# A change to a kernel

A Trainium2 kernel in raw Bass. Each change is traced through the code before it is run; then its result is given, and at the end why.

## The inputs

From the reference program:

~~~python
kernel_name = 'mk_decoder_postln_d2_seqx_r4_89a94b'
~~~

The reference program's inputs, by name, type and shape:

~~~text
x: float32 [8, 256, 512]
ctx_2048: float32 [8, 256, 512]
L0_attn_w_qkv: float32 [1536, 512]
L0_attn_w_out: float32 [512, 512]
L0_xattn_Wq: float32 [512, 512]
L0_xattn_bq: float32 [512]
L0_xattn_Wkv: float32 [512, 1024]
L0_xattn_bkv: float32 [1024]
L0_xattn_Wp: float32 [512, 512]
L0_xattn_bp: float32 [512]
L0_ffn_W0: float32 [2048, 512]
L0_ffn_bias0: float32 [2048]
L0_ffn_W1: float32 [512, 2048]
L0_ffn_bias1: float32 [512]
L1_attn_W_in: float32 [512, 1024]
L1_attn_conv_w: float32 [512, 512, 4]
L1_attn_conv_b: float32 [512]
L1_attn_W_x: float32 [512, 160]
L1_attn_W_dt: float32 [128, 512]
L1_attn_b_dt: float32 [512]
L1_attn_A_log: float32 [512, 16]
L1_attn_D: float32 [512]
L1_attn_W_out: float32 [512, 512]
L1_xattn_Wq: float32 [512, 512]
L1_xattn_Wg: float32 [512, 512]
L1_xattn_bg: float32 [512]
L1_xattn_Wkv: float32 [1024, 512]
L1_xattn_Wo: float32 [512, 512]
L1_ffn_gate: float32 [8, 512]
L1_ffn_expert_bias: float32 [8]
L1_ffn_w1: float32 [8, 256, 512]
L1_ffn_w2: float32 [8, 512, 256]
L1_ffn_w3: float32 [8, 256, 512]
L1_ffn_shared_w1: float32 [256, 512]
L1_ffn_shared_w2: float32 [512, 256]
L1_ffn_shared_w3: float32 [256, 512]
~~~

## The kernel

This version passes the check below. Parts that the changes do not touch are left out, as marked.

~~~python
from contextlib import ExitStack
import concourse.bass as bass
from concourse import mybir
F32 = mybir.dt.float32
F16 = mybir.dt.float16
BF16 = mybir.dt.bfloat16
I16 = mybir.dt.int16
ALU = mybir.AluOpType
ACT = mybir.ActivationFunctionType
AX = mybir.AxisListType
P = 128
B, S, D = 8, 256, 512
T = B * S
TT = T // P
TB = S // P
KD = D // P
H, HD = 16, 32
HQ = P // HD
EPS = 1e-5
SCALE = 1.0 / float(HD) ** 0.5
# ... lines 21 to 23 left out
ONE = 1
class Chain:
    def __init__(self, eng, sem, per=0, turn=0):
        self.eng, self.sem, self.per, self.turn, self.n = eng, sem, per, turn, 0
    def __call__(self, ins):
        self.n += 1
        ins.then_inc(self.sem, 1)
        self.eng.wait_ge(self.sem, ONE + self.turn * self.per + self.n)
    def end(self):
        assert self.n == self.per, (self.n, self.per)
def normalise(v, chain, y, out, ln, n):
    for t in range(TB):
        ins = v.bn_stats(ln.stats[:, t, :], y[:, t, :])
    chain(ins)
    v.sem_inc(ln.stats_seen, 1)
    for t in range(TB):
        ins = v.bn_aggr(ln.moments[:, t, :], ln.stats[:, t, :])
    chain(ins)
    v.tensor_scalar(ln.shifted[:, :], ln.moments[:, :, 1], EPS, None, ALU.add).then_inc(ln.shifted_ready, 1)
    v.wait_ge(ln.rstd_ready, ONE + n + 1)
    for t in range(TB):
        ins = v.tensor_scalar(out[:, t, :], y[:, t, :], ln.moments[:, t, 0:1], ln.rstd[:, t:t + 1],
                              ALU.subtract, ALU.mult)
# ... lines 47 to 50 left out
class Norm:
    def __init__(self, p):
        self.stats = p.sb("stats", [P, TB, 6])
        self.moments = p.sb("moments", [P, TB, 2])
        self.shifted = p.sb("shifted", [P, TB])
        self.rstd = p.sb("rstd", [P, TB])
        self.minus_half = p.sb("minus_half", [P, TB])
        self.stats_seen = p.sem("stats_seen")
        self.half_set = p.sem("half_set")
        self.shifted_ready = p.sem("shifted_ready")
        self.rstd_ready = p.sem("rstd_ready")
# ... lines 62 to 65 left out
def each(col, n):
    return col.rearrange("p (h o) -> p h o", o=1).to_broadcast([P, col.shape[-1], n])
# ... lines 68 to 72 left out
def to_features(pe, dst, w, at, xT, tiles=KD):
# ... lines 74 to 78 left out
def to_tokens(pe, dst, xT, w, at=0, width=D, tiles=KD, first=True, last=True):
# ... lines 80 to 91 left out
def stream(sp, load, store, first_loaded=False):
# ... lines 93 to 102 left out
class Phase:
    def __init__(self, nc, name):
        self.nc, self.name, self.stack, self.sems = nc, name, ExitStack(), []
# ... lines 106 to 109 left out
    def clear(self):
        self.nc.all_engine_barrier()
        nums = sorted(s.num for s in self.sems)
# ... lines 113 to 119 left out
    def sb(self, name, shape, dt=F32):
        return self.stack.enter_context(self.nc.sbuf_tensor(f"{self.name}_{name}", shape, dt))
    def ps(self, name, shape, dt=F32):
        return self.stack.enter_context(self.nc.psum_tensor(f"{self.name}_{name}", shape, dt))
    def sem(self, name, start=ONE):
        self.sems.append(self.stack.enter_context(self.nc.semaphore(f"{self.name}_{name}")))
        if start:
            self.nc.gpsimd.sem_inc(self.sems[-1], start)
        return self.sems[-1]
# ... lines 129 to 137 left out
def self_attention(nc, A, x_in, x_out):
    with Phase(nc, "sa") as p:
# ... lines 140 to 149 left out
        prob = [p.sb(f"prob{s}", [P, HQ, 3, P]) for s in (0, 1)]
        probT = [p.sb(f"probT{s}", [P, HQ, P]) for s in range(3)]
        top = p.sb("top", [P, HQ, 2])
        neg = [p.sb(f"neg{s}", [P, HQ, 2]) for s in (0, 1)]
        total = [p.sb(f"total{s}", [P, HQ, 2]) for s in (0, 1)]
        inv = p.sb("inv", [P, HQ, 2])
# ... lines 156 to 160 left out
        wide = p.ps("wide", [P, TB, D])
        sc = p.ps("sc", [P, 3, D])
        tp = p.ps("tp", [P, HQ, P])
# ... lines 164 to 175 left out
        block = p.block()
        def steps(eng, step, after_first=False):
# ... lines 178 to 188 left out
        def _(sp):
            sp.dma_start(ident[:, :], A["ident"]).then_inc(consts, 16)
            sp.dma_start(x[:, :, :], tokens(x_in, 0)).then_inc(x_loaded, 16)
            sp.dma_start(w_qkv[:, :, :], tiled(A["w_qkvT"])).then_inc(w_loaded, 16)
            sp.dma_start(mask[:, :, :], A["window_mask"]).then_inc(consts, 16)
            sp.dma_start(w_out[:, :, :], tiled(A["w_outT"])).then_inc(wo_loaded, 16)
            def step(n, s, has_y, back, has_a):
                if has_y:
                    sp.wait_ge(y_done, ONE + n - 1)
                    sp.dma_start(y[:, :, :], tokens(x_in, n - 1)).then_inc(res_loaded, 16)
                if has_a and not (isinstance(n, int) and n + 2 >= B):
                    sp.wait_ge(xT_ps, ONE + n + 2)
                    sp.dma_start(x[:, :, :], tokens(x_in, n + 2)).then_inc(x_loaded, 16)
                if has_y:
                    sp.wait_ge(y_done, ONE + n)
                    sp.dma_start(tokens(x_out, n - 1), y_out[:, :, :]).then_inc(stored, 16)
            steps(sp, step)
            sp.wait_ge(stored, ONE + 16 * B)
        @block.gpsimd
        def _(g):
            inverse_roots(g, ln)
        @block.tensor
        def _(pe):
            def scores(n, s, r):
# ... lines 213 to 223 left out
            def step(n, s, has_y, back, has_a):
                def values(r, between):
                    between(0)
                    pe.wait_ge(normed, ONE + n * HQ + r + 1)
                    for part in range(3):
                        pe.wait_ge(tp_sb, ONE + (n * HQ + r) * 3 + part)
# ... lines 230 to 244 left out
                def output(i):
                    if not has_y:
                        return
                    t, first = i // 2, i % 2 == 0
# ... lines 249 to 256 left out
                def turn_input():
# ... lines 258 to 262 left out
                    transpose_tokens(pe, as_features(wide), x, ident).then_inc(xT_ps, 1)
# ... lines 264 to 314 left out
        def _(act):
            def exps(n, s, r):
                act.wait_ge(neg_ready, ONE + n * HQ + r + 1)
                if not (isinstance(n, int) and n * HQ + r < 2):
                    act.wait_ge(tp_ps, ONE + (n * HQ + r - 1) * 3)
                for j in range(HQ):
                    act.activation(prob[r % 2][:, j, 0, :], masked[r % 2][:, j, 0, :], ACT.Exp, scale=SCALE,
                                   bias=neg[r % 2][:, j, 0:1], accum_out=total[r % 2][:, j, 0:1])
                    ins = act.activation(prob[r % 2][:, j, 1:3, :].rearrange("p a b -> p (a b)"),
                                         masked[r % 2][:, j, 1:3, :].rearrange("p a b -> p (a b)"), ACT.Exp,
                                         scale=SCALE, bias=neg[r % 2][:, j, 1:2],
                                         accum_out=total[r % 2][:, j, 1:2])
                ins.then_inc(prob_ready, 1)
            def step(n, s, has_y, back, has_a):
                copy = lambda dst, src: act.activation(flat(dst[:, :, :]), flat(src[:, :, :]), ACT.Copy)
                for r in range(HQ):
                    ahead(n, s, r + 1, back, has_a, exps) if back else None
                    if r == 0 and has_a:
                        act.wait_ge(xT_ps, ONE + n + 2)
                        copy(xT, wide).then_inc(xT_sb, 1)
                    if r == 1 and has_a:
                        act.wait_ge(q_ps, ONE + n + 2)
                        copy(q[1 - s], wide).then_inc(q_sb, 1)
                    if r == 2 and has_a:
                        act.wait_ge(k_ps, ONE + n + 2)
                        copy(k[1 - s], wide).then_inc(k_sb, 1)
                    if r == 3 and has_a:
                        act.wait_ge(v_ps, ONE + n + 2)
                        copy(val[1 - s], wide).then_inc(v_sb, 1)
                if back:
                    act.wait_ge(oT_ps, ONE + (n + 1) * HQ)
                    act.wait_ge(y_ps, ONE + n)
                    copy(oT, oT_psum).then_inc(oT_sb, 1)
# ... lines 348 to 351 left out
        def _(v):
            v.wait_ge(consts, ONE + 32)
            def soften(n, s, r):
# ... lines 355 to 364 left out
                v.sem_inc(sc_read, 1)
# ... lines 366 to 370 left out
            def divide(n, s, r):
# ... lines 372 to 375 left out
                v.tensor_tensor(prob[r % 2][:, :, 1:3, :].rearrange("p j a c -> p j (a c)"),
                                prob[r % 2][:, :, 1:3, :].rearrange("p j a c -> p j (a c)"),
                                inv[:, :, 1:2].to_broadcast([P, HQ, S]), ALU.mult).then_inc(normed, 1)
            def copies(n, s, r):
                for part in range(3):
                    v.wait_ge(tp_ps, ONE + (n * HQ + r) * 3 + part + 1)
                    v.wait_ge(oT_ps, ONE + n * HQ + r)
                    v.tensor_copy(probT[part][:, :, :], tp[:, :, :]).then_inc(tp_sb, 1)
            def step(n, s, has_y, back, has_a):
                last = Chain(v, chain_y, 3, n - 1)
                for r in range(HQ):
# ... lines 387 to 390 left out
                    if r == 0 and has_y:
# ... lines 392 to 394 left out
                        v.sem_inc(y_read, 1)
# ... lines 396 to 408 left out
def quantise_rows(v, chain, ps, bias, raw, peak, scale, inverse, factor):
    heads = lambda a: a.rearrange("p t (h d) -> p (t h) d", d=HD)
# ... lines 411 to 419 left out
def cross_projections(nc, A, x_in, keep):
    MOVES = 1 + TB * H // 8
    with Phase(nc, "xp") as p:
# ... lines 423 to 432 left out
        scale = [p.sb(f"scale{i}", [P, TB * H]) for i in (0, 1)]
        inverse = p.sb("inverse", [P, TB * H])
        q_int = p.sb("q_int", [P, TB, D], BF16)
        qT = p.sb("qT", [P, KD, S], BF16)
        kT = p.sb("kT", [3 * HD, H, S], BF16)
# ... lines 438 to 445 left out
        wide = [p.ps(f"wide{s}", [P, TB, D]) for s in range(3)]
        vt_ps = [p.ps(f"vt_ps{s}", [P, TB, D], BF16) for s in (0, 1)]
# ... lines 448 to 455 left out
        q_int_ready = p.sem("q_int_ready"); moved = p.sem("moved"); move_read = p.sem("move_read"); kept = p.sem("kept"); sp_waited = p.sem("sp_waited")
        v_int_ready = p.sem("v_int_ready"); vt_ready = p.sem("vt_ready"); vt_read = p.sem("vt_read")
        chain_v = p.sem("chain_v"); chain_g = p.sem("chain_g"); waited = p.sem("waited"); tail = p.sem("tail")
        block = p.block()
# ... lines 460 to 468 left out
        def _(sp):
# ... lines 470 to 476 left out
            def load(pair, s):
                n = pair * 2 + s
                sp.wait_ge(xT_ps, ONE + pair * 2)
                sp.dma_start(x[s][:, :, :], tokens(x_in, n)).then_inc(x_loaded[s], 16)
                sp.wait_ge(v_ps, ONE + pair * 2)
                sp.dma_start(cT[s][:, :, :], tiled(A["ctxT"])[:, :, bass.ds(n * S, S)]).then_inc(c_loaded[s], 16)
            def keep_q_k(pair, s):
                n = pair * 2 + s
                sp.wait_ge(move_read, ONE + (n + 1) * MOVES)
                sp.sem_inc(sp_waited, 1)
                sp.dma_start(tiled(keep.qT)[:, :, bass.ds(n * S, S)], qT[:, :, :]).then_inc(kept, 16)
                sp.dma_start(keep.kT.rearrange("h r t -> r h t")[:, :, bass.ds(n * S, S)], kT[:, :, :]).then_inc(kept, 16)
# ... lines 489 to 491 left out
        def _(pe):
            pe.wait_ge(consts, ONE + 64)
            def move(n, s):
                for u in range(MOVES):
# ... lines 496 to 498 left out
                    if u == 0:
                        pe.wait_ge(q_int_ready, ONE + n + 1)
                        pe.wait_ge(keep.ident_b_ready, ONE + 1)
                        ins = transpose_tokens(pe, as_features(bank), q_int, keep.ident_b)
                    else:
                        if u == 1:
                            pe.wait_ge(k_split_ready, ONE + n + 1)
                        t, first = (u - 1) // 2, (u - 1) % 2 * 8
# ... lines 507 to 511 left out
            def step(n, s, has_move):
# ... lines 513 to 537 left out
                for m in range(KD):
                    for c in range(KD):
                        ins = pe.matmul(wide[0][:, :, :].rearrange("p t (a s) -> p (t a) s", s=S)[:, m, :],
# ... lines 541 to 544 left out
            move(B - 1, 1)
            pe.wait_ge(move_read, ONE + B * MOVES)
            pe.wait_ge(v_int_ready, ONE + 1)
            for i in range(TT // TB):
                if i >= 2:
                    pe.wait_ge(vt_read, ONE + i - 1)
                for t in range(TB):
                    for m in range(KD):
                        at = (i * TB + t) * P
                        ins = pe.transpose(vt_ps[i % 2][:, t, m * P:(m + 1) * P], vT_int[:, m, at:at + P],
                                           keep.ident_b[:, :])
                ins.then_inc(vt_ready, 1)
        @block.scalar
        def _(act):
            act.wait_ge(consts, ONE + 64)
            act.activation(keep.ident_b[:, :], keep.ident[:, :], ACT.Copy).then_inc(keep.ident_b_ready, 1)
            def move_out(n, s):
                act.wait_ge(kept, ONE + n * 32)
                for u in range(MOVES):
                    act.wait_ge(moved, ONE + n * MOVES + u + 1)
                    bank = vt_ps[(n_banks(s) + u) % 2]
                    if u == 0:
                        ins = act.activation(flat(qT[:, :, :]), flat(bank[:, :, :]), ACT.Copy)
                    else:
                        t, first = (u - 1) // 2, (u - 1) % 2 * 8
                        ins = act.activation(kT[:, first:first + 8, t * P:(t + 1) * P],
                                             flat(bank[:, :, :])[0:3 * HD, :].rearrange("p (h c) -> p h c", c=P), ACT.Copy)
                    ins.then_inc(move_read, 1)
            def step(n, s, has_move):
                act.wait_ge(xT_ps, ONE + n + 1)
                act.wait_ge(q_ps, ONE + n)
                act.activation(flat(xT[:, :, :]), flat(wide[0][:, :, :]), ACT.Copy).then_inc(xT_sb, 1)
                if has_move:
                    move_out(n - 1, 1 - s)
            steps(act, step)
            move_out(B - 1, 1)
# ... lines 581 to 587 stand in the diff
            v.wait_ge(consts, ONE + 64)
            with v.Fori(0, B // 2) as pair:
                for s in (0, 1):
                    n = pair * 2 + s
                    chain = Chain(v, chain_v, 5 + 6 + 1, n)
                    v.wait_ge(k_ps, ONE + n + 1)
                    v.wait_ge(k_int_ready, ONE + n)
                    v.wait_ge(k_split_ready, ONE + n)
                    quantise_rows(v, chain, wide[2], b_k[:, :], raw, peak, scale[0], inverse, 1.0)
                    v.sem_inc(k_raw, 1)
                    v.tensor_scalar(k_int[:, :, :], raw[:, :, :], ROUND, ROUND, ALU.add, ALU.subtract)\
                        .then_inc(k_int_ready, 1)
                    v.wait_ge(k_int_ready, ONE + n + 1)
                    v.wait_ge(q_ps, ONE + n + 1)
                    quantise_rows(v, chain, wide[1], b_q[:, :], raw, peak, scale[1], inverse, SCALE)
                    v.sem_inc(q_raw, 1)
                    v.wait_ge(moved, ONE + n * MOVES)
                    v.tensor_scalar(q_int[:, :, :], raw[:, :, :], ROUND, ROUND, ALU.add, ALU.subtract)\
                        .then_inc(q_int_ready, 1)
                    chain(v.tensor_scalar(keep.q_scale[:, bass.ds(n * TB, TB), :],
                                          scale[1][:, :].rearrange("p (t h) -> p t h", h=H), 1.0, None, ALU.mult))
                    v.wait_ge(v_ps, ONE + n + 1)
                    for m in range(KD):
                        ins = v.tensor_scalar(vT[:, m:m + 1, bass.ds(n * S, S)],
                                              wide[0][:, :, :].rearrange("p t (a s) -> p (t a) s", s=S)[:, m:m + 1, :],
                                              b_v[:, m:m + 1], None, ALU.add)
                    ins.then_inc(v_sb, 1)
                    v.wait_ge(v_sb, ONE + n + 1)
                    chain.end()
            end = Chain(v, tail)
            end(v.tensor_reduce(v_peak[:, :], vT[:, :, :], AX.X, ALU.max, apply_absolute_value=True))
            end(v.tensor_scalar(keep.v_scale[:, :], v_peak[:, :], 1.0 / 127.0, 1e-8, ALU.mult, ALU.max))
            end(v.reciprocal(v_inv[:, :], keep.v_scale[:, :]))
            for m in range(KD):
                ins = v.tensor_scalar(vT[:, m, :], vT[:, m, :], v_inv[:, m:m + 1], ROUND, ALU.mult, ALU.add)
            end(ins)
            v.tensor_scalar(vT_int[:, :, :], vT[:, :, :], ROUND, None, ALU.subtract).then_inc(v_int_ready, 1)
        @block.gpsimd
        def _(g):
            with g.Fori(0, B // 2) as pair:
                for s in (0, 1):
                    n = pair * 2 + s
                    chain = Chain(g, chain_g, 5, n)
                    part = lambda i: k_split[s][:, :, :, i, :].rearrange("p t h d -> p (t h) d")
                    heads = lambda a: a[:, :, :].rearrange("p t (h d) -> p (t h) d", d=HD)
                    g.wait_ge(k_int_ready, ONE + n + 1)
                    chain(g.tensor_tensor(heads(k_val), heads(k_int), scale[0][:, :].rearrange("p (h o) -> p h o", o=1)
                                          .to_broadcast([P, TB * H, HD]), ALU.mult))
                    g.wait_ge(moved, ONE + pair * 2 * MOVES)
                    g.sem_inc(waited, 1)
                    chain(g.tensor_scalar(part(0), heads(k_val), 1.0, None, ALU.mult))
                    chain(g.tensor_tensor(heads(k_rest), heads(k_val), part(0), ALU.subtract))
                    g.sem_inc(waited, 1)
                    chain(g.tensor_scalar(part(1), heads(k_rest), 1.0, None, ALU.mult))
# ... lines 642 to 700 stand in the diff
                for a in range(3):
                    rows = slice(a * HD, (a + 1) * HD)
                    sp.dma_start(qT[s][rows, :], keep.qT.rearrange("(h r) t -> h r t", r=HD)[bass.ds(h, 1), :, :]
# ... lines 704 to 855 stand in the diff
                g.tensor_copy(scale[s][:, :], keep.q_scale[:, :, bass.ds(h, 1)].rearrange("p t o -> p (t o)"))
                g.tensor_copy(v_head[s][:, :, :], keep.v_int[:, :, bass.ds(h * HD, HD)]).then_inc(v_ready, 1)
            def body(h, s):
                g.wait_ge(tile_done, ONE + h * TT)
                g.sem_inc(waited, 1)
                stage_v(h + 1, (s + 1) % SLOTS)
            stage_v(0, 0)
            body(0, 0)
            body(1, 1)
            body(2, 2)
            with g.Fori(1, (H - 1) // SLOTS) as turn:
                for j in range(SLOTS):
                    body(turn * SLOTS + j, j)
def cross_output(nc, A, x_in, x_out, keep):
    with Phase(nc, "xo") as p:
        w = p.sb("w", [P, KD, D])
        b = p.sb("b", [P, D])
        x = [p.sb(f"x{s}", [P, TB, D]) for s in (0, 1)]
        o = [p.sb(f"o{s}", [P, TB, D]) for s in (0, 1)]
        xb = p.sb("xb", [P, TB, D])
        oT = p.sb("oT", [P, KD, S])
        y = p.sb("y", [P, TB, D])
        y_out = [p.sb(f"y_out{s}", [P, TB, D]) for s in (0, 1)]
        ln = Norm(p)
        oT_psum = [p.ps(f"oT_psum{s}", [P, KD, S]) for s in (0, 1)]
        y_psum = [p.ps(f"y_psum{s}", [P, TB, D]) for s in (0, 1)]
        w_loaded = p.sem("w_loaded")
        x_loaded = [p.sem(f"x_loaded{s}") for s in (0, 1)]
        o_loaded = [p.sem(f"o_loaded{s}") for s in (0, 1)]
        stored = [p.sem(f"stored{s}") for s in (0, 1)]
        oT_ps = p.sem("oT_ps"); oT_sb = p.sem("oT_sb"); y_ps = p.sem("y_ps"); y_read = p.sem("y_read")
        xb_ready = p.sem("xb_ready"); y_done = p.sem("y_done"); chain_v = p.sem("chain_v")
        block = p.block()
        @block.sync
        def _(sp):
            sp.dma_start(w[:, :, :], tiled(A["L0_xattn_Wp"])).then_inc(w_loaded, 16)
            sp.dma_start(b[:, :], over_partitions(A["L0_xattn_bp"], D)).then_inc(w_loaded, 16)
            def load(pair, s):
                n = pair * 2 + s
                sp.wait_ge(oT_ps, ONE + pair * 2)
                sp.dma_start(o[s][:, :, :].rearrange("p t d -> p (t d)"),
                             keep.o[:, bass.ds(n * TB, TB), :].rearrange("p t d -> p (t d)")).then_inc(o_loaded[s], 16)
                sp.wait_ge(xb_ready, ONE + pair * 2)
                sp.dma_start(x[s][:, :, :], tokens(x_in, n)).then_inc(x_loaded[s], 16)
            def store(pair, s):
                sp.wait_ge(y_done, ONE + pair * 2 + s + 1)
                sp.dma_start(tokens(x_out, pair * 2 + s), y_out[s][:, :, :]).then_inc(stored[s], 16)
            stream(sp, load, store)
            for s in (0, 1):
                sp.wait_ge(stored[s], ONE + 16 * (B // 2))
        @block.gpsimd
        def _(g):
            g.memset(ln.minus_half[:, :], -0.5).then_inc(ln.half_set, 1)
            g.wait_ge(ln.half_set, ONE + 1)
            g.wait_ge(w_loaded, ONE + 32)
            with g.Fori(0, B // 2) as pair:
                for s in (0, 1):
                    n = pair * 2 + s
                    g.wait_ge(x_loaded[s], ONE + pair * 16 + 16)
                    g.wait_ge(y_read, ONE + n)
                    g.tensor_tensor(xb[:, :, :], x[s][:, :, :],
                                    b[:, :].rearrange("p (o d) -> p o d", o=1).to_broadcast([P, TB, D]), ALU.add)\
                        .then_inc(xb_ready, 1)
                    inverse_root(g, ln, n)
# ... lines 920 to 942 left out
        def _(act):
            with act.Fori(0, B // 2) as pair:
                for s in (0, 1):
                    n = pair * 2 + s
                    act.wait_ge(oT_ps, ONE + n + 1)
                    act.wait_ge(y_ps, ONE + n)
                    for m in range(KD):
                        ins = act.activation(oT[:, m, :], oT_psum[s][:, m, :], ACT.Copy, scale=keep.v_scale[:, m:m + 1])
                    ins.then_inc(oT_sb, 1)
        @block.vector
        def _(v):
            with v.Fori(0, B // 2) as pair:
                for s in (0, 1):
                    n = pair * 2 + s
                    chain = Chain(v, chain_v, 3, n)
                    v.wait_ge(y_done, ONE + n)
                    v.wait_ge(y_ps, ONE + n + 1)
                    v.wait_ge(xb_ready, ONE + n + 1)
                    chain(v.tensor_tensor(y[:, :, :], y_psum[s][:, :, :], xb[:, :, :], ALU.add))
                    v.sem_inc(y_read, 1)
                    v.wait_ge(stored[s], ONE + pair * 16)
                    normalise(v, chain, y, y_out[s], ln, n).then_inc(y_done, 1)
                    chain.end()
def cross_attention(nc, A, x_in, x_out):
    with Phase(nc, "xa") as keep:
        keep.ident = keep.sb("ident", [P, P])
        keep.ident_b = keep.sb("ident_b", [P, P], BF16)
        keep.qT = nc.dram_tensor("xa_qT", [D, T], BF16, kind="Internal").ap()
        keep.kT = nc.dram_tensor("xa_kT", [H, 3 * HD, T], BF16, kind="Internal").ap()
        keep.v_int = keep.sb("v_int", [P, TT, D], BF16)
        keep.q_scale = keep.sb("q_scale", [P, TT, H])
        keep.v_scale = keep.sb("v_scale", [P, KD])
        keep.ident_b_ready = keep.sem("ident_b_ready")
        cross_projections(nc, A, x_in, keep)
        keep.o = keep.sb("o", [P, TT, D])
        cross_heads(nc, keep)
        cross_output(nc, A, x_in, x_out, keep)
def gelu_ffn(nc, A, x_in, x_out):
# ... lines 981 to 983 left out
    with Phase(nc, "gf") as p:
# ... lines 985 to 1011 left out
        block = p.block()
        chunks = [(w0, A["W0T"], c) for c in range(KD)] + [(w1, A["W1T"], c) for c in range(KD)]
        def part(w, c, i):
# ... lines 1015 to 1022 left out
        def _(sp):
# ... lines 1024 to 1034 left out
            def load(pair, s):
                sp.wait_ge(x_free[s], ONE + pair)
                sp.dma_start(x[s][:, :, :], tokens(x_in, pair * 2 + s)).then_inc(x_loaded[s], 16)
# ... lines 1038 to 1044 left out
        def _(g):
            for i, (w, _, c) in enumerate(chunks):
                g.wait_ge(rest_ready, ONE + i + 1)
                g.tensor_scalar(part(w, c, 1), rest[i % 2][:, :], 1.0, None, ALU.mult).then_inc(mid_ready, 1)
            inverse_roots(g, ln)
# ... lines 1050 to 1085 left out
        def _(act):
            def top(i):
                w, _, c = chunks[i]
                act.wait_ge(w_loaded[i % 2], ONE + 16 * (i // 2) + 16)
                act.activation(part(w, c, 0), whole[i % 2][:, :], ACT.Copy).then_inc(top_ready, 1)
            def turned(n):
                act.wait_ge(xT_ps, ONE + n + 1)
                act.wait_ge(hid_ps, ONE + n * HALVES)
                act.activation(flat(xT[:, :, :]), flat(xT_psum[:, :, :]), ACT.Copy).then_inc(xT_sb, 1)
            def step(n, s, more):
                act.wait_ge(y_ps, ONE + n - s)
                for m in range(KF):
                    if m % 2 == 0:
                        act.wait_ge(hid_ps, ONE + n * HALVES + m // 2 + 1)
                    ins = act.activation(hid[s][:, m, :], hid_psum[m // 2 % 3][:, m % 2, :], ACT.Gelu,
                                         bias=b0[:, m:m + 1])
# ... lines 1102 to 1110 left out
        def _(v):
            def remainder(i):
# ... lines 1113 to 1116 left out
                v.tensor_tensor(rest[i % 2][:, :], whole[i % 2][:, :], part(w, c, 0), ALU.subtract).then_inc(rest_ready, 1)
            remainder(0)
            for i, (w, _, c) in enumerate(chunks):
# ... lines 1120 to 1123 left out
                v.tensor_tensor(part(w, c, 2), rest[i % 2][:, :], part(w, c, 1), ALU.subtract).then_inc(split, 1)
            with v.Fori(0, B // 2) as pair:
                for s in (0, 1):
# ... lines 1127 to 1130 left out
                    v.sem_inc(y_read, 1)
                    chain(v.tensor_tensor(y[:, :, :], x[s][:, :, :], e[:, :, :], ALU.add))
                    v.sem_inc(x_free[s], 1)
# ... lines 1134 to 1136 left out
def state_space(nc, A, x_in, x_out):
    N = 16
# ... lines 1139 to 1141 left out
    HALF = N // 2
    CHUNKS = 2 * KD
    with Phase(nc, "ss") as p:
# ... lines 1145 to 1171 left out
        part = [p.sb(f"part{s}", [P, 2, S]) for s in (0, 1)]
        total = p.sb("total", [P, S])
# ... lines 1174 to 1194 left out
        block = p.block()
# ... lines 1196 to 1207 left out
        def _(sp):
# ... lines 1209 to 1219 left out
            def step(n, s, has_y, back, has_a, has_b):
# ... lines 1221 to 1233 left out
                if has_a:
                    sp.wait_ge(bc_out, ONE + 16 * (n + 2))
                    sp.wait_ge(drive_ready, ONE + (n + 1) * CHUNKS)
                    sp.dma_start(flat(b_all[:, :, :]), slot[:, 0:N * S].to_broadcast([P, N * S])).then_inc(b_in, 16)
                    sp.wait_ge(weighted, ONE + (n + 1) * CHUNKS)
                    sp.dma_start(flat(c_all[:, :, :]), slot[:, N * S:2 * N * S].to_broadcast([P, N * S])).then_inc(c_in, 16)
# ... lines 1240 to 1301 left out
        def _(act):
            act.wait_ge(consts, ONE + 80)
            act.activation(flat(a[:, :, :]), flat(a[:, :, :]), ACT.Exp).then_inc(a_ready, 1)
            act.wait_ge(a_ready, ONE + 2)
            act.wait_ge(padded, ONE + 1)
            def step(n, s, has_y, back, has_a, has_b):
                def decays(k):
                    if not (isinstance(n, int) and n * CHUNKS + k < 2):
                        act.wait_ge(scanned, ONE + n * CHUNKS + k - 1)
                    for i in range(HALF):
                        ins = act.activation(decay[k % 2][:, i, 1:], delta[:, k // 2, 1:], ACT.Exp,
                                             scale=a[:, k // 2, (k % 2) * HALF + i:(k % 2) * HALF + i + 1])
# ... lines 1314 to 1318 left out
                if has_b:
                    act.wait_ge(xT_ps, ONE + n + 3)
                    act.wait_ge(gate_ps, ONE + n + 1)
                    act.activation(flat(xT[s][:, :, :]), flat(w1[:, :, :]), ACT.Copy).then_inc(xT_sb, 1)
                if back:
                    decays(2)
                if has_b:
                    act.wait_ge(xc_ps, ONE + n + 3)
                    act.wait_ge(conv_ps, ONE + n + 2)
                    act.activation(xc[:, :, PAD:], as_features(w1), ACT.Copy).then_inc(xc_sb, 1)
# ... lines 1329 to 1338 left out
                if has_a:
# ... lines 1340 to 1342 left out
                    act.activation(bc[:, :], small[0:2 * N, 1, :], ACT.Copy).then_inc(dbc_sb, 1)
# ... lines 1344 to 1351 left out
                if has_a:
                    act.wait_ge(abs_ready, ONE + n + 2)
                    act.activation(flat(soft[:, :, :]), flat(soft[:, :, :]), ACT.Exp, scale=-1.0).then_inc(exp_z, 1)
                    act.wait_ge(exp_z, ONE + n + 2)
                    act.activation(flat(soft[:, :, :]), flat(soft[:, :, :]), ACT.Ln, bias=1.0).then_inc(soft_ready, 1)
                if back:
                    act.wait_ge(y_ps, ONE + n)
                    act.activation(flat(xs_held[:, :, :]), flat(xs[s][:, :, :]), ACT.Copy).then_inc(held, 1)
            steps(act, step)
        @block.gpsimd
        def _(g):
            g.memset(ln.minus_half[:, :], -0.5).then_inc(ln.half_set, 1)
            g.wait_ge(ln.half_set, ONE + 1)
            def post(n, s, m):
# ... lines 1366 to 1370 left out
                g.tensor_tensor(total[:, :], part[m % 2][:, 0, :], part[m % 2][:, 1, :], ALU.add).then_inc(added, 1)
                g.tensor_scalar(skipped[:, :], u[s][:, m, :], skip[:, m:m + 1], None, ALU.mult).then_inc(added, 1)
                g.wait_ge(added, ONE + (n * KD + m) * 3 + 2)
                g.tensor_tensor(total[:, :], total[:, :], skipped[:, :], ALU.add).then_inc(added, 1)
                g.wait_ge(added, ONE + (n * KD + m) * 3 + 3)
                g.tensor_tensor(out[:, m, :], total[:, :], gate[s][:, m, :], ALU.mult).then_inc(m_done, 1)
            def step(n, s, has_y, back, has_a, has_b):
                def drive(k):
                    if not (isinstance(n, int) and n * CHUNKS + k < 2):
                        g.wait_ge(summed, ONE + n * CHUNKS + k - 1)
                    g.tensor_tensor(state[k % 2][:, :, :], spread(du[:, k // 2, :], HALF),
                                    b_all[:, (k % 2) * HALF:(k % 2 + 1) * HALF, :], ALU.mult).then_inc(drive_ready, 1)
# ... lines 1383 to 1404 left out
        def _(v):
# ... lines 1406 to 1411 left out
            v.tensor_scalar(flat(a[:, :, :]), flat(a[:, :, :]), -1.0, None, ALU.mult).then_inc(a_ready, 1)
            def step(n, s, has_y, back, has_a, has_b):
# ... lines 1414 to 1420 left out
                def chunk(k):
                    m, half = k // 2, k % 2
# ... lines 1423 to 1475 left out
def linear_attention(nc, A, x_in, x_out):
    SMALL = 1e-6
    with Phase(nc, "la") as p:
# ... lines 1479 to 1518 left out
        block = p.block()
# ... lines 1520 to 1527 left out
        def _(sp):
            sp.dma_start(ident[:, :], A["ident"]).then_inc(consts, 16)
            sp.dma_start(blocks[:, :], A["blocks"]).then_inc(consts, 16)
            sp.dma_start(block_sums[:, :], A["block_sums"]).then_inc(consts, 16)
            sp.dma_start(b_g[:, :], over_partitions(A["L1_xattn_bg"], D)).then_inc(consts, 16)
            sp.dma_start(w_kv[:, :, :], tiled(A["wkvT"])).then_inc(kv_loaded, 16)
            for tile, name in ((w_q, "wqT"), (w_g, "wgT"), (w_o, "woT")):
                sp.dma_start(tile[:, :, :], tiled(A[name])).then_inc(w_loaded, 16)
            def load(pair, s):
                n = pair * 2 + s
                sp.wait_ge(v_ps, ONE + pair * 2)
                sp.dma_start(cT[s][:, :, :], tiled(A["ctxT"])[:, :, bass.ds(n * S, S)]).then_inc(c_loaded[s], 16)
                sp.wait_ge(x_free[s], ONE + pair)
                sp.dma_start(x[s][:, :, :], tokens(x_in, n)).then_inc(x_loaded[s], 16)
            def store(pair, s):
                sp.wait_ge(y_done, ONE + pair * 2 + s + 1)
                sp.dma_start(tokens(x_out, pair * 2 + s), y_out[s][:, :, :]).then_inc(stored[s], 16)
            stream(sp, load, store)
            for s in (0, 1):
                sp.wait_ge(stored[s], ONE + 16 * (B // 2))
        @block.gpsimd
        def _(gp):
            inverse_roots(gp, ln)
# ... lines 1551 to 1667 left out
def experts(nc, A, x_in, x_out):
    E = 8
    HID = 256
    KH = HID // P
    with Phase(nc, "ex") as p:
# ... lines 1673 to 1679 left out
        bias = p.sb("bias", [P, E])
        order = p.sb("order", [P, E])
        ident = p.sb("ident", [P, P])
        ident_b = p.sb("ident_b", [P, P], BF16)
        x = [p.sb(f"x{s}", [P, TB, D]) for s in (0, 1)]
        xT = p.sb("xT", [P, KD, S])
        score = p.sb("score", [P, TB, E])
# ... lines 1687 to 1704 left out
        tp = [p.ps(f"tp{i}", [P, KD, S], BF16) for i in (0, 1)]
# ... lines 1706 to 1713 left out
        block = p.block()
# ... lines 1715 to 1722 left out
        def _(sp):
            sp.dma_start(ident[:, :], A["ident"]).then_inc(consts, 16)
            sp.dma_start(order[:, :], A["order"]).then_inc(consts, 16)
            sp.dma_start(bias[:, :], over_partitions(A["L1_ffn_expert_bias"], E)).then_inc(consts, 16)
            sp.dma_start(router[:, :, :], tiled(A["routerT"])).then_inc(consts, 16)
            for tile, name in ((s1, "s1T"), (s3, "s3T"), (s2, "s2T")):
                sp.dma_start(tile[:, :, :], tiled(A[name])).then_inc(s_loaded, 16)
            def load(pair, s):
                sp.wait_ge(x_free[s], ONE + pair)
                sp.dma_start(x[s][:, :, :], tokens(x_in, pair * 2 + s)).then_inc(x_loaded[s], 16)
            def store(pair, s):
                sp.wait_ge(y_done, ONE + pair * 2 + s + 1)
                sp.dma_start(tokens(x_out, pair * 2 + s), y_out[s][:, :, :]).then_inc(stored[s], 16)
            stream(sp, load, store)
            for s in (0, 1):
                sp.wait_ge(stored[s], ONE + 16 * (B // 2))
        @block.gpsimd
        def _(g):
            for tile, name in ((w1, "w1T"), (w3, "w3T"), (w2, "w2T")):
                g.dma_start(tile[:, :, :], tiled(A[name])).then_inc(e_loaded, 16)
            inverse_roots(g, ln)
            g.wait_ge(e_loaded, 48)
        @block.tensor
        def _(pe):
# ... lines 1747 to 1762 left out
            def step(n, s, more):
# ... lines 1764 to 1766 left out
                def turn(e):
# ... lines 1768 to 1903 left out
def layouts(i):
# ... lines 1905 to 1908 left out
    keep = np.stack([late, early, late], 1)
    return {
# ... lines 1911 to 1927 left out
        "order": np.tile(np.arange(8, 0, -1, dtype=np.float32), (P, 1)),
# ... lines 1929 to 1943 left out
~~~

## The check

Each version is built for the chip and then run in the instruction-level simulator with its race detector on. The run must end, and the outputs must be finite and agree with the reference within bounds. A version can fail by a data race, a semaphore race, a deadlock, NaN or inf, wrong values, a read of memory that it has not written, or a refusal by the build. The simulator fills memory that was never written with NaN and refuses most reads of bytes that still belong to an earlier tile. The race detector takes semaphore waits and drains, with what follows from them, as order. Queue order serves between TensorE's matmuls and transposes, except in the row-tile case below; on another engine it does not order a compute instruction's write after an earlier compute instruction's read, whatever the distance. It also counts as data races, when nothing orders them, two engines on one PSUM bank and 32-partition quadrant, reads included; two matmuls from different row tiles of one tiling mode into one bank and quadrant; and two Pool instructions in which different Q7 cores both read or both write the same 16 partitions, the cores being counted from each operand's start partition. A wait on an engine's compute instruction covers its earlier compute instructions. Most reads of SBUF or PSUM bytes last written under another tensor's name are refused, padding included.

## Change 1, to the kernel above

~~~diff
--- before.py
+++ after.py
@@ -581,7 +581,8 @@
             for i in range(TT // TB):
                 act.wait_ge(vt_ready, ONE + i + 1)
                 act.activation(keep.v_int[:, i * TB:(i + 1) * TB, :].rearrange("p t d -> p (t d)"),
-                               vt_ps[i % 2][:, :, :].rearrange("p t d -> p (t d)"), ACT.Copy).then_inc(vt_read, 1)
+                               vt_ps[i % 2][:, :, :].rearrange("p t d -> p (t d)"), ACT.Copy, scale=WHOLE)\
+                    .then_inc(vt_read, 1)
             act.wait_ge(vt_read, ONE + TT // TB)
         @block.vector
         def _(v):
@@ -642,59 +643,44 @@
                     chain(g.tensor_tensor(part(2), heads(k_rest), part(1), ALU.subtract))
                     g.sem_inc(k_split_ready, 1)
                     chain.end()
-KEYS = 1024
 SLOTS = 3
-GROUP = 8
-GROUPS = TT // GROUP
-USES = TT * GROUPS
-class Transposes:
-    def __init__(self):
-        self.order = []
-        for t in range(TT):
-            self.order += [(t, 0), (t, 1)]
-        self.by = {}
-        for u, (t, g) in enumerate(self.order):
-            self.by[u] = "a" if g == 1 else "v"
-        self.count = {e: sum(x == e for x in self.by.values()) for e in "av"}
-    def use(self, t, g):
-        return self.order.index((t, g))
-    def copied(self, eng, sems, h, u):
-        e = self.by[u % USES]
-        eng.wait_ge(sems[e], ONE + h * self.count[e] + sum(self.by[i] == e for i in range(u + 1)))
+RING = 4
+LAG = 3
+WIDE = 1536
+NARROW = T - WIDE
+WHOLE = 2.0 ** 24
 def cross_heads(nc, keep):
-    tr = Transposes()
     with Phase(nc, "xh") as p:
         qT = [p.sb(f"qT{s}", [3 * HD, T], BF16) for s in range(SLOTS)]
         kT = [p.sb(f"kT{s}", [3 * HD, T], BF16) for s in range(SLOTS)]
         v_head = [p.sb(f"v_head{s}", [P, TT, HD], BF16) for s in range(SLOTS)]
         scale = [p.sb(f"scale{s}", [P, TT]) for s in range(SLOTS)]
         minus = [p.sb(f"minus{s}", [P, TT]) for s in range(SLOTS)]
-        prob = [p.sb(f"prob{s}", [P, 2 * KEYS], I16) for s in (0, 1)]
-        probT = [p.sb(f"probT{s}", [P, TT, P], BF16) for s in (0, 1)]
-        top = p.sb("top", [P, 3])
+        prob = [p.sb(f"prob{s}", [P, T], I16) for s in range(RING)]
+        probT = [p.sb(f"probT{s}", [P, TT, P], I16) for s in range(RING)]
+        top = p.sb("top", [P, 2])
         low = p.sb("low", [P, 1])
         bias = [p.sb(f"bias{s}", [P, 1]) for s in (0, 1)]
         total = [p.sb(f"total{s}", [P, 2, TT]) for s in range(SLOTS)]
         both = p.sb("both", [P, TT])
         inv = p.sb("inv", [P, TT])
-        sc = [p.ps(f"sc{i}", [P, KEYS]) for i in range(SLOTS)]
-        tp = p.ps("tp", [P, GROUP * P], BF16)
+        wide = [p.ps(f"wide{i}", [P, WIDE]) for i in (0, 1)]
+        narrow = p.ps("narrow", [P, NARROW])
         o = p.ps("o", [P, TT, HD])
-        scores_ready = p.sem("scores_ready"); bias_ready = p.sem("bias_ready"); exp_done = p.sem("exp_done")
-        tp_ready = p.sem("tp_ready")
-        copied = {"a": p.sem("copied_by_scalar"), "v": p.sem("copied_by_vector")}
+        wide_ready = p.sem("wide_ready"); narrow_ready = p.sem("narrow_ready")
+        bias_ready = p.sem("bias_ready"); exp_done = p.sem("exp_done")
+        turned = [p.sem(f"turned{s}") for s in range(RING)]
         tile_done = p.sem("tile_done"); o_read = p.sem("o_read")
         chain_v = p.sem("chain_v"); chain_o = p.sem("chain_o")
         waited = p.sem("waited"); v_ready = p.sem("v_ready")
         loaded = [p.sem(f"loaded{s}") for s in range(SLOTS)]; sp_waited = p.sem("sp_waited")
         block = p.block()
+        LAPS = TT // RING
         def heads(eng, body):
             body(0, 0)
             with eng.Fori(0, (H - 1) // SLOTS) as turn:
                 for j in range(1, SLOTS + 1):
                     body(turn * SLOTS + j, j % SLOTS)
-        def row(s, i):
-            return sc[(2 * TT * s + i) % SLOTS]
         @block.sync
         def _(sp):
             def load(h, s):
@@ -704,152 +690,108 @@
                                  .rearrange("h r t -> (h r) t")).then_inc(loaded[s], 16)
                     sp.dma_start(kT[s][rows, :], keep.kT[bass.ds(h, 1), rows, :].rearrange("h r t -> (h r) t"))\
                         .then_inc(loaded[s], 16)
-            def following(h, s):
-                sp.wait_ge(tile_done, ONE + h * TT)
-                sp.sem_inc(sp_waited, 1)
-                load(h + 1, (s + 1) % SLOTS)
+            def body(h, s, following, first=False):
+                for t in range(TT):
+                    sp.wait_ge(exp_done, ONE + h * 2 * TT + 2 * t + 2)
+                    sp.sem_inc(sp_waited, 1)
+                    if t >= RING or not first:
+                        sp.wait_ge(tile_done, ONE + h * TT + t - RING + 1)
+                    sp.sem_inc(sp_waited, 1)
+                    sp.dma_start_transpose(probT[t % RING][:, :, :], prob[t % RING][:, :]).then_inc(turned[t % RING], 16)
+                    if t == LAG:
+                        load(following, (s + 1) % SLOTS)
             load(0, 0)
-            for h in range(SLOTS):
-                following(h, h)
-            with sp.Fori(1, (H - 1) // SLOTS) as turn:
-                for j in range(SLOTS):
-                    following(turn * SLOTS + j, j)
-            sp.wait_ge(tile_done, ONE + (H - 1) * TT)
-            load(0, H % SLOTS)
+            body(0, 0, 1, True)
+            with sp.Fori(0, (H - 1) // SLOTS - 1) as turn:
+                for j in range(1, SLOTS + 1):
+                    body(turn * SLOTS + j, j % SLOTS, turn * SLOTS + j + 1)
+            for h in range(H - SLOTS, H):
+                body(h, h % SLOTS, (h + 1) % H)
             for s in range(SLOTS):
                 sp.wait_ge(loaded[s], ONE + 96 * len(range(s, H + 1, SLOTS)))
         @block.tensor
         def _(pe):
-            def score(s, i):
-                t, half = i // 2, i % 2
-                for c in range(2):
-                    at = half * KEYS + c * D
-                    pe.matmul(row(s, i)[:, c * D:(c + 1) * D], qT[s][:, t * P:(t + 1) * P],
-                              kT[s][:, at:at + D], start=True, stop=True).then_inc(scores_ready, 1)
-            def move(h, t, g):
-                tr.copied(pe, copied, h, tr.use(t, g) - 1)
-                for j in range(GROUP):
-                    b = g * GROUP + j
-                    ins = pe.transpose(tp[:, j * P:(j + 1) * P], prob[t % 2][:, b * P:(b + 1) * P].bitcast(BF16),
-                                       keep.ident_b[:, :])
-                ins.then_inc(tp_ready, 1)
-            def values(h, s, t, g):
-                tr.copied(pe, copied, h, tr.use(t, g))
-                for j in range(GROUP):
-                    b = g * GROUP + j
-                    ins = pe.matmul(o[:, t, :], probT[t % 2][:, b, :], v_head[s][:, b, :],
+            def score(s, t, out, at):
+                for c in range(out.shape[-1] // D):
+                    ins = pe.matmul(out[:, c * D:(c + 1) * D], qT[s][:, t * P:(t + 1) * P],
+                                    kT[s][:, at + c * D:at + (c + 1) * D], start=True, stop=True)
+                return ins
+            def score_wide(s, t):
+                score(s, t, wide[t % 2], 0).then_inc(wide_ready, 1)
+            def score_narrow(s, t):
+                score(s, t, narrow, WIDE).then_inc(narrow_ready, 1)
+            def values(h, s, t):
+                pe.wait_ge(turned[t % RING], ONE + 16 * (h * LAPS + t // RING + 1))
+                if t == 0:
+                    pe.wait_ge(o_read, ONE + h)
+                for b in range(TT):
+                    ins = pe.matmul(o[:, t, :], probT[t % RING][:, b, :].bitcast(F16), v_head[s][:, b, :],
                                     start=(b == 0), stop=(b == TT - 1))
-                if g == GROUPS - 1:
-                    ins.then_inc(tile_done, 1)
+                ins.then_inc(tile_done, 1)
+            def body(h, s):
+                up = (s + 1) % SLOTS
+                for t in range(TT):
+                    pe.wait_ge(exp_done, ONE + h * 2 * TT + 2 * t + 1)
+                    score_narrow(s, t + 1) if t + 1 < TT else score_narrow(up, 0)
+                    if t == LAG + 1:
+                        values(h, s, 0)
+                    if t > LAG:
+                        values(h, s, t - LAG)
+                    elif t < LAG and not isinstance(h, int):
+                        values(h - 1, (s - 1) % SLOTS, TT + t - LAG)
+                    pe.wait_ge(exp_done, ONE + h * 2 * TT + 2 * t + 2)
+                    if t + 2 == TT:
+                        pe.wait_ge(loaded[up], ONE + (h + 1 - up) * 32 + 96)
+                    score_wide(s, t + 2) if t + 2 < TT else score_wide(up, t + 2 - TT)
+            pe.wait_ge(loaded[0], ONE + 96)
+            score_wide(0, 0)
+            score_narrow(0, 0)
+            score_wide(0, 1)
+            heads(pe, body)
+            for t in range(TT - LAG, TT):
+                values(H - 1, (H - 1) % SLOTS, t)
+        @block.scalar
+        def _(act):
             def body(h, s):
                 first = isinstance(h, int)
                 for t in range(TT):
-                    for half in range(2):
-                        i = 2 * t + half
-                        pe.wait_ge(exp_done, ONE + h * 2 * TT + i + 1)
-                        if i + SLOTS < 2 * TT:
-                            score(s, i + SLOTS)
-                        else:
-                            if i + SLOTS == 2 * TT:
-                                up = (s + 1) % SLOTS
-                                pe.wait_ge(loaded[up], ONE + (h + 1 - up) * 32 + 96)
-                            score((s + 1) % SLOTS, i + SLOTS - 2 * TT)
-                        past = (h, s, t - 1) if t > 0 else (h - 1, (s - 1) % SLOTS, TT - 1)
-                        if half == 0 and t == 2:
-                            pe.wait_ge(o_read, ONE + h)
-                            values(h, s, 0, 0)
-                            values(h, s, 0, 1)
-                        if half == 0 and t != 1 and not (first and t == 0):
-                            values(*past, 0)
-                        move(h, t, half)
-                        if half == 0 and t != 1 and not (first and t == 0):
-                            values(*past, 1)
-            pe.wait_ge(keep.ident_b_ready, ONE + 1)
-            pe.wait_ge(loaded[0], ONE + 96)
-            for i in range(SLOTS):
-                score(0, i)
-            heads(pe, body)
-            for g in range(GROUPS):
-                values(H - 1, (H - 1) % SLOTS, TT - 1, g)
-        def copy_out(eng, tr_out, s, h, t, g):
-            u = tr.use(t, g)
-            eng.wait_ge(tp_ready, ONE + h * USES + u + 1)
-            if t >= 2:
-                eng.wait_ge(tile_done, ONE + h * TT + t - 1)
-            else:
-                eng.wait_ge(tile_done, ONE + h * TT)
-            tr_out(probT[t % 2][:, g * GROUP:(g + 1) * GROUP, :].rearrange("p b q -> p (b q)"),
-                   tp[:, :].bitcast(I16)).then_inc(copied[tr.by[u]], 1)
-        @block.scalar
-        def _(act):
-            copy = lambda out, src: act.activation(out, src, ACT.Copy)
-            def exps(h, s, t, half):
-                act.activation(prob[t % 2][:, half * KEYS:(half + 1) * KEYS], row(s, 2 * t + half)[:, :],
-                               ACT.Exp, bias=bias[t % 2][:, :], scale=scale[s][:, t:t + 1],
-                               accum_out=total[s][:, half, t:t + 1]).then_inc(exp_done, 1)
-            def body(h, s):
-                for t in range(TT):
                     act.wait_ge(bias_ready, ONE + h * TT + t + 1)
-                    exps(h, s, t, 0)
-                    if t > 0:
-                        copy_out(act, copy, s, h, t - 1, 1)
-                    elif not isinstance(h, int):
-                        copy_out(act, copy, (s - 1) % SLOTS, h - 1, TT - 1, 1)
-                    exps(h, s, t, 1)
+                    if t >= RING or not first:
+                        act.wait_ge(turned[t % RING], ONE + 16 * (h * LAPS + t // RING))
+                    act.activation(prob[t % RING][:, WIDE:], narrow[:, :], ACT.Exp, bias=bias[t % 2][:, :],
+                                   scale=scale[s][:, t:t + 1], accum_out=total[s][:, 1, t:t + 1]).then_inc(exp_done, 1)
+                    act.activation(prob[t % RING][:, 0:WIDE], wide[t % 2][:, :], ACT.Exp, bias=bias[t % 2][:, :],
+                                   scale=scale[s][:, t:t + 1], accum_out=total[s][:, 0, t:t + 1]).then_inc(exp_done, 1)
             act.preload_act_table_set("exp_and_others")
             heads(act, body)
-            copy_out(act, copy, (H - 1) % SLOTS, H - 1, TT - 1, 1)
         @block.vector
         def _(v):
-            copy = lambda out, src: v.tensor_copy(out, src)
-            def invert(h, s):
+            def finish(h, s):
                 chain = Chain(v, chain_o, 2, h)
                 v.wait_ge(exp_done, ONE + (h + 1) * 2 * TT)
                 chain(v.tensor_tensor(both[:, :], total[s][:, 0, :], total[s][:, 1, :], ALU.add))
                 chain(v.reciprocal(inv[:, :], both[:, :]))
                 chain.end()
-            def finish(h):
                 v.wait_ge(tile_done, ONE + (h + 1) * TT)
-                v.tensor_tensor(keep.o[:, :, bass.ds(h * HD, HD)], o[:, :, :],
-                                inv[:, :].rearrange("p (t o) -> p t o", o=1).to_broadcast([P, TT, HD]), ALU.mult)\
-                    .then_inc(o_read, 1)
-            def maximum(h, s, i):
-                scores = row(s, i % (2 * TT))
-                if i % 2 == 0:
-                    v.wait_ge(scores_ready, ONE + h * 4 * TT + 2 * i + 2)
-                    return v.tensor_reduce(top[:, 0:1], scores[:, :], AX.X, ALU.max)
-                for c in range(2):
-                    v.wait_ge(scores_ready, ONE + h * 4 * TT + 2 * i + c + 1)
-                    ins = v.tensor_reduce(top[:, 1 + c:2 + c], scores[:, c * D:(c + 1) * D], AX.X, ALU.max)
-                return ins
+                v.tensor_tensor(keep.o[:, :, bass.ds(h * HD, HD)], o[:, :, :], each(inv[:, :], HD), ALU.mult)                    .then_inc(o_read, 1)
             def body(h, s):
                 first = isinstance(h, int)
                 chain = Chain(v, chain_v, TT * 2 + 1, h)
                 v.wait_ge(v_ready, ONE + h + 1)
                 chain(v.tensor_scalar(minus[s][:, :], scale[s][:, :], -1.0, None, ALU.mult))
                 for t in range(TT):
-                    chain(maximum(h, s, 2 * t + 1))
+                    v.wait_ge(wide_ready, ONE + h * TT + t + 1)
+                    v.tensor_reduce(top[:, 0:1], wide[t % 2][:, :], AX.X, ALU.max)
+                    v.wait_ge(narrow_ready, ONE + h * TT + t + 1)
+                    chain(v.tensor_reduce(top[:, 1:2], narrow[:, :], AX.X, ALU.max))
                     chain(v.tensor_reduce(low[:, :], top[:, :], AX.X, ALU.max))
                     v.tensor_scalar(bias[t % 2][:, :], low[:, :], minus[s][:, t:t + 1], LN255,
                                     ALU.mult, ALU.add).then_inc(bias_ready, 1)
-                    if t > 0:
-                        copy_out(v, copy, s, h, t - 1, 0)
-                    elif not first:
-                        copy_out(v, copy, (s - 1) % SLOTS, h - 1, TT - 1, 0)
-                    if t + 1 < TT:
-                        maximum(h, s, 2 * t + 2)
-                    else:
-                        maximum(h, (s + 1) % SLOTS, 2 * TT)
-                    if t == 0 and not first:
-                        invert(h - 1, (s - 1) % SLOTS)
-                    if t == 1 and not first:
-                        finish(h - 1)
+                    if t == LAG and not first:
+                        finish(h - 1, (s - 1) % SLOTS)
                 chain.end()
-            maximum(0, 0, 0)
             heads(v, body)
-            copy_out(v, copy, (H - 1) % SLOTS, H - 1, TT - 1, 0)
-            invert(H - 1, (H - 1) % SLOTS)
-            finish(H - 1)
+            finish(H - 1, (H - 1) % SLOTS)
         @block.gpsimd
         def _(g):
             def stage_v(h, s):
~~~

### Trace

1. The diff, hunk by hunk.
- Hunk 1: the ScalarE copy from `vt_ps` to `keep.v_int` gains `scale=WHOLE` (2^24).
- Hunk 2: `Transposes`, `tp`, `sc` and the semaphores `scores_ready`, `tp_ready`, `copied` go. `prob` and `probT` become rings of `RING = 4`, both I16. PSUM becomes `wide[0..1]` [P,1536], `narrow` [P,512] and `o`. New semaphores are `wide_ready`, `narrow_ready` and `turned[0..3]`.
- Hunk 3, SP: a `dma_start_transpose` per tile, and the head load at `t == LAG`.
- Hunk 3, PE: the transposes go; `values` reads `probT.bitcast(F16)` and lags by 3 tiles.
- Hunk 3, ACT: two Exp per tile, narrow first; the copies go.
- Hunk 3, DVE: two maxima into `top` [P,2]; `invert` merges into `finish`, called at `t == LAG`.

2. Space. Each `wide` is 6 KiB (3 banks), `narrow` is 2 KiB and `o` is 16×32×4 = 2 KiB: 3+3+1+1 = 8 banks. Each matmul writes D = 512 columns, one bank. In SBUF, `prob` and `probT` take 4×4 KiB each, 16 KiB more than before. With `qT`/`kT` at 24 KiB and `keep` near 50 KiB, the total is far under the limit.

3. Values. `WHOLE` is a module name, defined before the function runs. Exp with `LN255` writes integers 0..255 into I16. Read as F16, integer k is the subnormal k·2^-24, and `v_int` carries 2^24, exact in BF16, so the product is k·v. Does TensorE keep F16 subnormals, and may an F16 stationary operand meet a BF16 moving one? The Trainium skill does not say; both stay open. The Trainium skill, "DMA: Bandwidth & Descriptors", asks a DMA transpose for an HWDGE queue, an SBUF destination and a 2-byte type, and names only bf16 and fp16. SP, SBUF and the element size fit; acceptance of I16 and of the [P,16,P] destination is also open. All transposes come from SP, a single stream.

4. `narrow` and `wide` reuse. With g = 16h+t, PE waits `exp_done` ≥ 2g+1 (narrow Exp of g), then writes `narrow` for g+1. It waits 2g+2 (wide Exp), then writes `wide[t % 2]` for g+2. ACT's Exp of g follows `bias_ready` g+1, which follows the chained DVE maxima of g, and DVE's next maxima of the same bank wait for `narrow_ready` or `wide_ready` from matmuls that PE issues after these `exp_done` waits, so DVE and ACT never read a bank unordered. Prologue counts: `wide_ready` 2, `narrow_ready` 1; DVE tile g needs g+1 of each. At t=14 PE waits `loaded[up]`: h=0 gives up=1 and 96; h=2 gives up=0 and 192; h=15 gives up=1 and 15×32+96 = 576, the sixth load of slot 1. The counts agree.

5. `prob` and `probT` rings. SP transposes tile g after `exp_done` ≥ 2g+2 and `tile_done` ≥ g−3, so `values(g-4)` has read `probT[t % 4]`. ACT rewrites `prob[t % 4]` after `turned` ≥ 16(4h + t//4), the transpose of g−4. PE reads after 16(4h + t//4 + 1). The next increment of the same `turned` needs `tile_done` ≥ g+1, so one transpose per semaphore is in flight.

6. Head loads. At t=3 of head h ≥ 1, SP has waited `tile_done` ≥ 16h and `exp_done` ≥ 32h+8. Slot (s+1)%3 was last read for head h−2, long finished. In head 0 the slot is fresh. SP runs head 0, heads 1..12 in `Fori(0, 4)` and 13..15 after it. Slot totals are 6, 6 and 5 loads, matching `len(range(s, 17, 3))`.

7. Is there a cycle? `values(h, s, 0)` runs at t=4 and waits `o_read` ≥ h. `finish(h-1)` runs at DVE t=3, after `bias_ready` of tile 3, and waits `tile_done` ≥ 16h, which PE reaches at t=2 with `values(h-1, 15)`. That needs the transpose of (h−1,15), which needs `values(h-1, 11)` from PE t=14 of the head before. In head 0, SP t=4 needs `tile_done` 1 from PE t=4, which needs `exp_done` 9; ACT t=4 needs only the transpose of tile 0 and the bias of tile 4. Every wait is met. PE skips the lagging `values` only for the Python integer h=0, since `heads` passes loop expressions afterwards. `o` is read by DVE after `tile_done` and rewritten after `o_read`.

8. `top`, `low`, `bias` inside a head. `top[:, 0:1]` of tile t+1 follows the chained `low` reduce. `low` of t+1 is written after the bias op of t reads it: the chain wait on the `narrow` maximum of t+1 covers earlier DVE instructions. `bias[t % 2]` of g+2 is written after `wide_ready` ≥ g+3, whose matmul followed `exp_done` ≥ 2g+2, so both Exp reads of tile g are complete.

9. `finish` buffers. `both` of the next head follows many chain waits. `inv` is rewritten after the chain wait on the add, which covers the earlier multiply that read it. `total[s]` is rewritten three heads later, after `bias_ready` values that follow `finish`. `minus[s]` likewise has three slots.

10. GpSimd keeps its wait: `g.wait_ge(tile_done, ONE + h * TT)`, then `stage_v(h + 1, (s + 1) % SLOTS)` writes `scale` and `v_head` of the slot last used by head h−2. `tile_done` ≥ 16h means every `values` of head h−1 is complete, which follows all Exp of that head through `turned`. DVE's read of `scale` for `minus` precedes `bias_ready`. PE's read of `v_head[s]` is ordered by `v_ready` → `minus` → `bias_ready` → `exp_done` → `turned`.

11. Removed waits. `pe.wait_ge(keep.ident_b_ready, ...)` goes with the transposes; `ident_b` is no longer read here. The `tp_ready`, `copied` and `tile_done` waits of `copy_out` go with `tp`. One consequence needs a test: at the end ACT no longer waits on anything after the last Exp, and PE writes `narrow` and `wide` for a dummy head 0. Those writes follow `exp_done` ≥ 2g+1 and 2g+2, and nobody reads them. The last transposes are all awaited by PE in the closing `values` loop, and `finish(15)` waits `tile_done` ≥ 256.

12. ACT neighbours. The two Exp of a tile write disjoint columns of `prob` and different halves of `total`; both only read `bias` and `scale`. `prob[:, WIDE:]` holds keys 1536..2047 from `score(s, t, narrow, WIDE)`, so block b of `probT` pairs with `v_head[s][:, b, :]` if the transpose acts per 128 columns. Every byte of `probT` read is written under that name first.

13. Weighing. The printed lines show no unordered access, ambiguous wait or cycle. The open points of step 3 lie with the builder and the treatment of subnormals: a refusal would come first, wrong values second. The riskiest new access is the transposing DMA overwriting `probT[t % RING]` while PE may read it, closed by `sp.wait_ge(tile_done, ONE + h * TT + t - RING + 1)`. The forecast is a pass, with moderate confidence.

Verdict before the run: it passes the check (chance of passing: 62 in 100).

### Result

The version passed the check. It also gave the right result on a Trainium2 chip.

## Why change 1 passed

A near version failed with a data race:

~~~text
PsumBankConflict: PSUM bank conflict (core 0): DVE READ(xh_o) and the earlier PE WRITE(xh_o) both use PSUM bank 7, partitions 0-31, and nothing orders them: the earlier instruction is PE instruction #2372 and engine DVE is only synchronized with PE instructions through #2356.
Prior Instruction I-5065 :  PE Matmult out=[dt.float32@xh_o_set+256:[[512, 128], [1, 32]]] in=[dt.bfloat16@xh_v_head0_set+480:[[512, 128], [1, 32]], dt.float16@xh_probT0_set+1920:[[2048, 128], [1, 128]]] start_tensor_calc=False stop_tensor_calc=True tile_size=(128, 128) tile_position=(0, 0)  update:S[xh_tile_done]++1
[cut]
~~~

From that version to this one (the hunks that bear on the fault; 3 others are left out):

~~~diff
--- before.py
+++ after.py
@@ -723,6 +723,6 @@
             def values(h, s, t):
                 pe.wait_ge(turned[t % RING], ONE + 16 * (h * LAPS + t // RING + 1))
-                if t % HALF == 0:
-                    pe.wait_ge(o_read, ONE + 2 * h + t // HALF - 1) if not (isinstance(h, int) and h == 0) else None
+                if t == 0:
+                    pe.wait_ge(o_read, ONE + h)
                 for b in range(TT):
                     ins = pe.matmul(o[:, t, :], probT[t % RING][:, b, :].bitcast(F16), v_head[s][:, b, :],
@@ -734,7 +734,9 @@
                     pe.wait_ge(exp_done, ONE + h * 2 * TT + 2 * t + 1)
                     score_narrow(s, t + 1) if t + 1 < TT else score_narrow(up, 0)
-                    if t >= LAG:
+                    if t == LAG + 1:
+                        values(h, s, 0)
+                    if t > LAG:
                         values(h, s, t - LAG)
-                    elif not isinstance(h, int):
+                    elif t < LAG and not isinstance(h, int):
                         values(h - 1, (s - 1) % SLOTS, TT + t - LAG)
                     pe.wait_ge(exp_done, ONE + h * 2 * TT + 2 * t + 2)
@@ -765,14 +767,12 @@
         @block.vector
         def _(v):
-            def finish(h, s, part):
-                chain = Chain(v, chain_o, 4, h)
-                chain.n = 2 * part
-                tiles = slice(part * HALF, (part + 1) * HALF)
-                v.wait_ge(exp_done, ONE + h * 2 * TT + (part + 1) * TT)
-                chain(v.tensor_tensor(both[:, :], total[s][:, 0, tiles], total[s][:, 1, tiles], ALU.add))
+            def finish(h, s):
+                chain = Chain(v, chain_o, 2, h)
+                v.wait_ge(exp_done, ONE + (h + 1) * 2 * TT)
+                chain(v.tensor_tensor(both[:, :], total[s][:, 0, :], total[s][:, 1, :], ALU.add))
                 chain(v.reciprocal(inv[:, :], both[:, :]))
-                v.wait_ge(tile_done, ONE + h * TT + (part + 1) * HALF)
-                v.tensor_tensor(keep.o[:, tiles, bass.ds(h * HD, HD)], o[:, tiles, :], each(inv[:, :], HD), ALU.mult)\
-                    .then_inc(o_read, 1)
+                chain.end()
+                v.wait_ge(tile_done, ONE + (h + 1) * TT)
+                v.tensor_tensor(keep.o[:, :, bass.ds(h * HD, HD)], o[:, :, :], each(inv[:, :], HD), ALU.mult)                    .then_inc(o_read, 1)
             def body(h, s):
                 first = isinstance(h, int)
@@ -788,11 +788,9 @@
                     v.tensor_scalar(bias[t % 2][:, :], low[:, :], minus[s][:, t:t + 1], LN255,
                                     ALU.mult, ALU.add).then_inc(bias_ready, 1)
-                    if t == 4 and not first:
-                        finish(h - 1, (s - 1) % SLOTS, 1)
-                    if t == 12:
-                        finish(h, s, 0)
+                    if t == LAG and not first:
+                        finish(h - 1, (s - 1) % SLOTS)
                 chain.end()
             heads(v, body)
-            finish(H - 1, (H - 1) % SLOTS, 1)
+            finish(H - 1, (H - 1) % SLOTS)
         @block.gpsimd
         def _(g):
~~~

The exposed place is `o`: [P, 16, 32] fp32 is 2 KiB per partition, so all sixteen tiles share one PSUM bank. The Trainium skill, "PSUM — Partial Sum Buffer", says two engines on one bank and quadrant collide even on disjoint columns, and the message applies the same rule.

Two waits alternate the bank's use. DVE reads only after `v.wait_ge(tile_done, ONE + (h + 1) * TT)`, when all of a head's `values` are complete. PE's next write is tile 0 of the following head, issued at `t == LAG + 1` and held by `pe.wait_ge(o_read, ONE + h)`.

The near version read half of `o` at `t == 12` through `finish(h, s, 0)`, whose wait on the matmuls was only `tile_done` ≥ 16h+8 (`HALF`, whose value is not printed, taken as 8), tiles 0 to 7. The PE write in the message has offset +256 = 8×32, tile 8, with `v_head0` +480 and `probT0` +1920, block 15: the last matmul of `values(h, s, 8)`. DVE is synchronized through #2356, sixteen instructions before #2372, likely the `score_narrow` for tile 12 that precedes those sixteen matmuls. The reader is likely that half-`finish`. The near version on a chip: not run.

The trace in hindsight. There are two slips of wording: step 2's 512 columns hold for the score matmuls, while a `values` matmul writes 32, and step 11's `copied` waits stood in PE's `move` and `values`, not in `copy_out`. Steps 5 and 7 decided it: the ring waits and the `tile_done`/`o_read` pair. Step 7 closed `o` in one line without joining it to step 2's single bank, and step 13 ranked the `probT` overwrite riskiest; the near version broke at `o`.

The simulator pass settles the build's acceptance of the I16 transpose and the F16-by-BF16 matmul. The chip run settles, for these inputs, step 3's subnormal doubt and step 12's per-128-column layout. Step 3's range 0..255 was inferred from the name `LN255`, whose value is not printed.

To carry over. When a change reschedules the evacuation of a PSUM accumulator that fits in one bank, check that the reader's wait covers every matmul into that bank and quadrant, and that the next matmul waits for the read; disjoint columns give no protection.
